# A change to a kernel

A Trainium2 kernel in raw Bass. Each change is traced through the code before it is run; then its result is given, and at the end why.

## The inputs

From the reference program:

~~~python
kernel_name = 'mk_decoder_preln_d1_seqx_r4_e66c12'
~~~

The reference program's inputs, by name, type and shape:

~~~text
x: float32 [16, 100, 512]
ctx_2048: float32 [16, 361, 512]
L0_attn_w_qkv: float32 [3072, 512]
L0_attn_w_o: float32 [512, 2048]
L0_attn_qn_g: float32 [128]
L0_attn_qn_b: float32 [128]
L0_attn_kn_g: float32 [128]
L0_attn_kn_b: float32 [128]
L0_xattn_Wq: float32 [512, 512]
L0_xattn_Wk: float32 [512, 512]
L0_xattn_Wv: float32 [512, 512]
L0_ffn_W_up: float32 [2048, 512]
L0_ffn_W_gate: float32 [2048, 512]
L0_ffn_W_down: float32 [512, 2048]
~~~

## The kernel

This version passes the check below. Parts that the changes do not touch are left out, as marked.

~~~python
from contextlib import ExitStack
import numpy as np
import concourse.bass as bass
from concourse import mybir
F32 = mybir.dt.float32
F16 = mybir.dt.float16
BF16 = mybir.dt.bfloat16
I32 = mybir.dt.int32
ALU = mybir.AluOpType
ACT = mybir.ActivationFunctionType
AX = mybir.AxisListType
NB, S, DM = 16, 100, 512
TW = 125
TL = 13
KT = DM // 128
# ... lines 16 to 22 left out
KC = 126
# ... lines 24 to 28 left out
FE = 2048
# ... lines 30 to 41 left out
UB = 4
ET = FE // 128
# ... lines 44 to 72 left out
    at = np.arange(4 * TW).reshape(4, TW).T % S
# ... lines 74 to 76 left out
def rows_of(i):
    return min(TW, NB * S - i * TW)
# ... lines 79 to 82 left out
def pieces(i):
    first, found = i * TW, []
# ... lines 85 to 88 left out
def ring(b):
    at = b * S % (2 * TW)
    first = min(S, 2 * TW - at)
# ... lines 92 to 119 left out
def unit_tiles(u):
    return range(3 * u, 3 * u + 3 if u < 3 else TL)
def unit_cols(u):
    return sum(rows_of(i) for i in unit_tiles(u))
class Steps:
    def __init__(self, eng, sem):
        self.eng, self.sem, self.n = eng, sem, 0
    def did(self, ins):
        ins.then_inc(self.sem, 1)
        self.n += 1
    def wait(self, back=0):
        self.eng.wait_ge(self.sem, self.n - back)
# ... lines 132 to 134 left out
def build(nc, x, wqkv, wo, wx, ctxt, wffn, gains, bcols, consts, rope, out):
    with ExitStack() as ctx:
        def sb(name, shape, dt=F32):
            return ctx.enter_context(nc.sbuf_tensor(name, shape, dt))
        def sem(name):
            return ctx.enter_context(nc.semaphore(name))
        xres = sb("xres", [128, TL, DM])
# ... lines 142 to 149 left out
        tub = sb("tub", [128, 2048])
        alo = sb("alo", [128, 2048])
# ... lines 152 to 154 left out
        def carver(region=arena):
            at = [0]
            def carve(shape, dt=F32):
                n = int(np.prod(shape[1:]))
                words = n * (2 if dt in (F16, BF16) else 4) // 4
                v = region[0:shape[0], at[0]:at[0] + words]
                at[0] += words
                if dt != F32:
                    v = v.bitcast(dt)
                names = "abcd"[:len(shape) - 1]
                if len(names) > 1:
                    v = v.rearrange(f"p ({' '.join(names)}) -> p {' '.join(names)}",
                                    **{k: n for k, n in zip(names[1:], shape[2:])})
                return v
            return carve
        carve = carver()
# ... lines 171 to 173 left out
        carve = carver()
        raw = [carve([128, 4, 512]) for _ in range(2)]
        ctxs = carve([128, KT, CTXP])
        ch = carve([128, KT, CTXP], F16)
        cl = carve([128, KT, CTXP], F16)
# ... lines 179 to 182 left out
        carve([128, 12288 - 4096 - 2 * CTXP * KT - 2 * TD * CTXP - 2 * (NT - TD) * NC * KP - 3 * XH * VW])
        vw.append(carve([KC, 2, XH * VW]))
# ... lines 185 to 187 left out
        carve = carver()
        xstage = [carve([128, KT, 512]) for _ in range(2)]
        carve([128, ctxs.shape[1] * CTXP * 2])
        xstage.append(carve([128, KT, 512]))
        carve = carver()
        carve([128, 2 * 6 * KT * 256])
        wstage = [stage[:, 0], stage[:, 1]] + [carve([128, KT, 512]) for _ in range(4)]
        ostage = [xres[:, 5:9], xres[:, 9:13], wstage[4], alo[:, :].rearrange("p (k n) -> p k n", k=KT)]
        fslots = [stage[:, 0], stage[:, 1]] + [wxhl[:, n * 3072:n * 3072 + 2048].rearrange("p (k n) -> p k n", k=KT)
                                               for n in range(2)]
        carve = carver(stageb)
        pTh = carve([S, H * S], F16)
        pTl = carve([S, H * S], F16)
        ah = carve([128, H, 2 * TW], F16)
        carve = carver(alo)
        al = carve([128, H, 2 * TW], F16)
        carve = carver(alo)
        oT = carve([128, NT, 2, 2 * TW])
        carve = carver(wxhl)
        xh = carve([128, KT, 4 * TW], F16)
        xl = carve([128, KT, 4 * TW], F16)
# ... lines 209 to 211 left out
        carve = carver(tub)
        tb = carve([TW, 2, 512])
        ub = carve([TW, 2, 512])
        carve = carver(tub)
# ... lines 216 to 222 stand in the diff
        osum = carve([TW, DM])
        wmid = carve([128, 4, 512], BF16)
        carve = carver(region2)
        zb = carve([TW, 5, 512])
        carve = carver(region2)
        xsq = carve([KC, 2, 512])
        xssq = carve([KC, 128])
        xrstd = [carve([KC, 128]) for _ in range(2)]
        xnw = carve([KC, 2, 128])
        oinv = carve([TW, XH])
# ... lines 233 to 245 stand in the diff
        stats = sb("stats", [TW, 6])
        mv = sb("mv", [TW, 2])
        stats3 = sb("stats3", [TW, UB, 6])
        statc3 = sb("statc3", [TW, UB, 6])
        mv3 = sb("mv3", [TW, UB, 2])
        ms3 = sb("ms3", [TW, UB])
        rs3 = sb("rs3", [TW, UB])
# ... lines 253 to 255 left out
        xn = sb("xn", [TW, DM])
# ... lines 257 to 263 left out
        vv0 = sb("vv", [S, 2, HKV * D], F16)
        early = sb("early", [128, 2048])
        carve = carver(early)
        cossin = carve([128, 4, 2 * D])
        gain = carve([128, 4 * D])
        vt = carve([TW, 2, HKV * D], F16)
        vvs = [vv0, carver(early)([S, 2, HKV * D], F16)]
        wearly = early[:, :].bitcast(BF16).rearrange("p (t k n) -> p t k n", t=2, k=4)
        wf = [wearly[:, 0], wearly[:, 1], wmid] + [wlate[:, n] for n in range(9)]
        vx += [qk0[0:KC].rearrange("p g h s -> p (g h s)")[:, NT * 2 * S:NT * 2 * S + XH * VW], vx2]
        negm = sb("negm", [S, H])
        rsum = sb("rsum", [S, H])
# ... lines 276 to 281 stand in the diff
        C = [Call[:, i * 512:(i + 1) * 512] for i in range(4)]
        def hidden_banks(u, e):
            return A if u == 0 and e == 0 else C[2 * (e % 2):2 * (e % 2) + 2]
        ld_c, ld_c2 = sem("ld_c"), sem("ld_c2")
        ld_half, ld_r, ld_b, ld_r2 = sem("ld_half"), sem("ld_r"), sem("ld_b"), sem("ld_r2")
        ld_g = sem("ld_g")
        ld_x1, ld_x2 = sem("ld_x1"), sem("ld_x2")
        ld_x0 = sem("ld_x0")
        ld_v = [sem(f"ld_v{n}") for n in range(2)]
        ld_x = sem("ld_x")
        ld_w = [sem(f"ld_w{j}") for j in range(10)]
        ld_wx = [sem(f"ld_wx{j}") for j in range(3)]
        d_tab = sem("d_tab")
        pe_cen, a_cen, d_cen, a_whi, d_wlo = sem("pe_cen"), sem("a_cen"), sem("d_cen"), sem("a_whi"), sem("d_wlo")
        d_step = sem("d_step")
        PER = dict(pe_xT=1, pe_qk=5, pe_v=1, pe_zT=5, pe_s=4, pe_pT=4, pe_av=4, pe_o=1,
# ... lines 298 to 300 left out
                   pe_xT2=1, pe_q=1, pe_qT=1, pe_proj=6, pe_T=1, pe_sc=6, pe_pv=4, pe_oT=2,
                   a_ctx=1, a_x2=1, a_sqq=1, a_sq2=3, a_v2=3, a_T=1, a_e=6, a_o=4, a_abs=3,
                   d_xn2=1, d_ctx=1, d_x2=1, d_ssqq=1, d_ssq2=3, d_rstd2=1, d_qT=1, d_on=2, d_x2out=2,
# ... lines 304 to 310 stand in the diff
                if n[0] == who:
                    eng.sem_inc(sig[n], PER[n])
        def count(name, b, n):
            return sig[name], (b + 1) * PER[name] + n
        def staged(j):
            if j < 6:
                return wstage[j], ld_w[j], 16
            if j < 10:
                return ostage[j - 6], ld_w[j], 16
# ... lines 320 to 326 stand in the diff
        def written(c, b):
            return kw[c], 4 * 16 * sum(c < 2 or not short(n) for n in range(1, b + 1))
        FIRST_UNITS = {1: 1, 3: 2, 4: 3}
# ... lines 330 to 332 left out
        d_warm, a_ws, g_wlo, a_z = sem("d_warm"), sem("a_ws"), sem("g_wlo"), sem("a_z")
        g_hl, d_hl = sem("g_hl"), sem("d_hl")
        ld_f = [sem(f"ld_f{j}") for j in range(4)]
        def fstaged(n):
            slot, turn = SLOTS[n], SLOTS[:n + 1].count(SLOTS[n])
# ... lines 338 to 343 stand in the diff
            for t in range(i + 1):
                for b, _, _, _ in pieces(t):
                    n[b % 2] += 16
            return list(zip(ld_v, n))
        def landed_batch(b):
            return ld_v[b % 2], 16 * sum(c == b or (c < b and c % 2 == b % 2) for t in range(TL) for c, _, _, _ in pieces(t))
        @block.sync
        def _(sp):
            sp.dma_start(xres[:, 0, :], x[:, 0, :]).then_inc(ld_x0, 16)
# ... lines 353 to 356 left out
            for j in range(1, 6):
                dst, loaded, _ = staged(j)
# ... lines 359 to 362 left out
                elif j == 2:
                    sp.dma_start(cst[:, C_COST:C_END], consts[:, C_COST:C_END]).then_inc(ld_c2, 16)
                    sp.dma_start(bcol[:], bcols).then_inc(ld_b, 16)
                elif j == 3:
                    sp.dma_start(cossin[:, 1], rope[:, 1]).then_inc(ld_r, 16)
                elif j == 4:
                    sp.dma_start(xres[:, 1:3, :], x[:, 1:3, :]).then_inc(ld_x1, 16)
            sp.dma_start(cossin[:, 2:4], rope[:, 2:4]).then_inc(ld_r2, 16)
            for j in range(6, 10):
                if j == 8:
                    sp.dma_start(xres[:, 3:5, :], x[:, 3:5, :]).then_inc(ld_x, 16)
                    sp.wait_ge(pe_cen, 10)
                dst, loaded, _ = staged(j)
                sp.dma_start(dst, wo[:, W_GROUP[j]]).then_inc(loaded, 16)
            sp.wait_ge(d_tab, 10)
            for i in range(TL):
# ... lines 379 to 382 left out
                if i == 1:
                    sp.wait_ge(g_wlo, 3)
                    sp.wait_ge(d_wlo, 2)
                    sp.dma_start(xres[:, 5:TL, :], x[:, 5:TL, :]).then_inc(ld_x2, 16)
            sp.wait_ge(*count("pe_qk", TL - 1, 5))
            sp.wait_ge(*count("pe_v", TL - 1, 1))
            for j in range(3):
                dst, loaded, _ = staged(10 + j)
# ... lines 391 to 399 left out
            def tile(n):
                dst, loaded, _ = fstaged(n)
                sp.dma_start(dst, wffn[:, 4 * (n % 3) + n // 3]).then_inc(loaded, 16)
            def keys_out(b, c):
                sp.wait_ge(*count("d_kt", b, c + 1))
                for n in range(4):
                    block = slice(32 * n, 32 * n + 32)
# ... lines 407 to 410 left out
                    sp.dma_start(dst, kts[block, c].rearrange("j (t r i) -> j t r i", t=NT - TD, r=4)).then_inc(kw[c], 16)
# ... lines 412 to 430 left out
            sp.wait_ge(*count("d_x1", TL - 1, 1))
            for b in range(NB - 2):
# ... lines 433 to 444 left out
                elif b == NB // 2 + 3:
# ... lines 446 to 448 left out
            for n in range(3, 12):
                if n < 5:
                    sp.wait_ge(d_tern, 2 * (n - 1))
                elif n < 7:
                    sp.wait_ge(*count("pe_proj", NB - 1, 6))
                else:
                    sp.wait_ge(d_tern, 2 * (n - 3))
# ... lines 456 to 466 stand in the diff
            credit(pool, "g")
            def w_of(i, j):
# ... lines 469 to 486 left out
            def normed(b, par):
                pool.wait_ge(*count("d_rstd2", b, 1))
                q = [(rows_of(q_tile(b)), 3, "g_qn")] if q_tile(b) is not None else []
                last = 1 if short(b) else 2
                for rows, slot, done in [(KC, 0, "g_kn"), (KC, 1, "g_kn")] + q + [(KC, 2, "g_kn")][0:last - 1]:
                    r = xrstd[par][0:rows, slot * XH:(slot + 1) * XH].unsqueeze(2).broadcast_to([rows, XH, XD])
                    t = raw[par][0:rows, slot].rearrange("p (h d) -> p h d", h=XH)
                    pool.tensor_tensor(t, t, r, ALU.mult).then_inc(sig[done], 2 if slot == 1 and last == 1 else 1)
            def ones(v):
                pool.memset(v[:, :, XD:VW], 1.0).then_inc(g_ones, 1)
            def members(b):
# ... lines 498 to 500 left out
                pool.tensor_copy(vx[b % 3].rearrange("p (h v) -> p h v", h=XH)[:, :, XD:VW],
                                 cst[0:KC, at:at + 1].unsqueeze(2).broadcast_to([KC, XH, 1])).then_inc(sig["g_m"], 1)
            def w_lo(j, nth):
                dst, hi = (wql[:, j], wqh[:, j]) if j < 6 else (wohl[:, W_GROUP[j], 1], wohl[:, W_GROUP[j], 0])
                pool.wait_ge(a_ws, nth)
                pool.tensor_tensor(dst.rearrange("p k n -> p (k n)"), staged(j)[0].rearrange("p k n -> p (k n)"),
                                   hi.rearrange("p k n -> p (k n)"), ALU.subtract).then_inc(g_wlo, 1)
# ... lines 508 to 515 left out
            def turn(b):
# ... lines 517 to 522 left out
                for (i, j), more in zip(new, (1, 1, 1, 1, 0)):
                    w_of(i, j)
                    for _ in range(more):
# ... lines 526 to 546 left out
            members(0)
            members(1)
            normed(0, 0)
# ... lines 550 to 555 stand in the diff
                    members(b + 2)
                if b == NB // 2:
                    pool.wait_ge(d_fsc, 1)
# ... lines 559 to 563 left out
            for e in range(ET):
# ... lines 565 to 567 left out
                pool.tensor_tensor(hl[e % 2][:, 0:n], hd[e % 2][:, 0:n], hh[e % 2][:, 0:n], ALU.subtract)\
                    .then_inc(g_hl, 1)
        @block.scalar
        def _(act):
            credit(act, "a")
            def w_centred(j, half):
                act.wait_ge(pe_cen, 2 * j + half + 1)
                act.activation(wqh[:, j, 2 * half:2 * half + 2],
                               Call[:, half * 1024:half * 1024 + 1024].rearrange("p (k n) -> p k n", k=2),
                               ACT.Copy, scale=SW).then_inc(a_cen, 1)
            def w_hi(j):
# ... lines 579 to 582 left out
                elif 8 <= j < 10:
                    act.wait_ge(g_wlo, {8: 1, 9: 2}[j])
                elif j == 10:
                    act.wait_ge(*count("d_u", TL - 1, 5))
                dst = wqh[:, j] if j < 6 else wohl[:, W_GROUP[j], 0] if j < 10 else wxh[:, j - 10]
                act.activation(dst, src, ACT.Copy, scale=SW).then_inc(a_whi, 1)
            def w_scaled(j):
                act.activation(staged(j)[0], staged(j)[0], ACT.Copy, scale=SW).then_inc(a_ws, 1)
            def z_part(i, j):
                act.wait_ge(*count("d_rstd", i, 1))
                act.wait_ge(*count("g_w", i, j + 1))
                for h in range(4):
                    z = zb[:, j, h * D:(h + 1) * D]
                    ins = act.activation(z, z, ACT.Copy, scale=rstd[:, 4 * j + h:4 * j + h + 1])
# ... lines 597 to 613 left out
            def v_of(i):
# ... lines 615 to 619 left out
                act.activation(vt[0:n, 0], A[1][0:n, :], ACT.Copy, scale=SV / (SX * SW)).then_inc(sig["a_v"], 1)
# ... lines 621 to 644 left out
            def ctx_hi(b):
                act.wait_ge(ld_ctx, (b + 1) * 16)
                act.wait_ge(*count("pe_proj", b - 1, 6))
                act.activation(ch, ctxs, ACT.Copy, scale=SX).then_inc(sig["a_ctx"], 1)
            def x2_hi(i, bank):
                n, at = rows_of(i), i % 4 * TW
                act.wait_ge(*count("pe_xT2", i, 1))
                if i >= 4:
                    act.wait_ge(*count("pe_q", i - 4, 1))
                elif i == 0:
                    act.wait_ge(*count("g_w", TL - 1, 5))
                act.activation(x2h[:, :, at:at + n], bank[:, 0:KT * n].rearrange("p (k s) -> p k s", k=KT), ACT.Copy)\
                   .then_inc(sig["a_x2"], 1)
            def keep_q(i, par):
                rows = rows_of(i)
                act.wait_ge(*count("pe_q", i, 1))
# ... lines 661 to 663 left out
                act.activation(sq[0:rows, 0], A[par][0:rows, :], ACT.Square).then_inc(sig["a_sqq"], 1)
# ... lines 665 to 676 left out
            def values(b, c, par):
                last = c == (1 if short(b) else 2)
# ... lines 679 to 691 left out
                ins.then_inc(sig["a_v2"], 2 if last and c == 1 else 1)
            def keys_back(b, t):
# ... lines 694 to 697 left out
                ins = act.activation(kT0[:, b % 2, t, 0:whole], B[0][:, 0:whole], ACT.Copy)
                if b < NB - 1:
                    act.wait_ge(*count("pe_sc", b - 1, T_UNITS[t]))
                    ins = act.activation(kT0[:, 1 - b % 2, t, 2 * KC + own:CTXP], B[0][:, tail + own:tail + KC], ACT.Copy)
                ins.then_inc(sig["a_T"], 1)
            def first_keys_back(t):
                act.wait_ge(pe_T0, t + 1 - TD)
                own = own_rows(0)
                act.activation(kTd[:, 0, t - TD].rearrange("p (c n) -> p c n", c=NC)[:, :, 0:KC],
                               B[0][:, 0:CTXP].rearrange("p (c n) -> p c n", c=NC), ACT.Copy)
                act.activation(kTd[:, 1, t - TD, 2 * KP + own:2 * KP + KC], B[0][:, 2 * KC + own:CTXP], ACT.Copy)\
# ... lines 709 to 718 left out
            def out_back(b, t):
# ... lines 720 to 722 left out
                for at, lo, hi in ring(b):
                    ins = act.activation(oT[:, t, :, at:at + hi - lo],
                                         B[1][:, 0:2 * S].rearrange("p (f s) -> p f s", f=2)[:, :, lo:hi], ACT.Copy)
# ... lines 726 to 728 left out
                    act.wait_ge(ld_f[s % 2], (s - s % 2) * 8 + 16)
                act.activation(stage[:, s % 2, w], stage[:, s % 2, w], ACT.Abs, accum_out=asum[:, w, s, :])\
                   .then_inc(sig["a_abs"], 1)
# ... lines 732 to 741 stand in the diff
            for j in range(5):
                if j < 4:
                    for half in range(2):
# ... lines 745 to 748 left out
                elif j == 2:
                    w_scaled(5)
                elif j == 4:
# ... lines 752 to 801 left out
            act.wait_ge(*count("pe_zT", TL - 1, 5))
# ... lines 803 to 816 left out
            act.wait_ge(*count("pe_o", TL - 1, 1))
            exp2(0, 0)
            keep_q(1, 1)
            def turn(b, par, end):
# ... lines 821 to 856 left out
                if end < 2:
# ... lines 858 to 861 left out
                if end == 2:
                    act.activation(fsc[:, 15:16], cst[:, C_ONE:C_ONE + 1], ACT.Silu)
                if end < 1:
                    ctx_hi(b + 2)
                if end < 2:
# ... lines 867 to 875 left out
            def silu(u, e):
                act.wait_ge(*count("pe_up", u, e + 1))
                if e >= 2:
                    act.wait_ge(*count("d_hd", u, e - 1))
                else:
                    act.wait_ge(*count("d_hd", u - 1, 15 + e))
                n = unit_cols(u)
                act.activation(sg[e % 2][:, 0:n], hidden_banks(u, e)[0][:, 0:n], ACT.Silu, scale=fsc[:, 6:7])\
                   .then_inc(sig["a_sg"], 1)
            def hidden_hi(u, e):
                act.wait_ge(*count("d_hd", u, e + 1))
                if e >= 2:
                    act.wait_ge(*count("pe_dn", u, e - 1))
                elif e == 1:
                    act.wait_ge(*count("pe_y", unit_tiles(u - 1)[-1], 1))
                else:
                    act.wait_ge(*count("pe_dn", u - 1, 15))
# ... lines 893 to 909 stand in the diff
        @block.vector
        def _(dve):
            credit(dve, "d")
# ... lines 913 to 926 left out
            def row_stats(i, var):
                n = rows_of(i)
                st.chain(dve.bn_stats(stats[0:n], xres[0:n, i, :]))
# ... lines 930 to 932 left out
            def normed(i, rs):
                n = rows_of(i)
                dve.wait_ge(*count("pe_xT", i - 1, 1))
                dve.tensor_scalar(xn[0:n], xres[0:n, i, :], mv[0:n, 0:1], rs[0:n], ALU.subtract, ALU.mult)\
                   .then_inc(sig["d_xn"], 1)
            def x_lo(i, bank):
                n, at = rows_of(i), i % 4 * TW
                dve.wait_ge(*count("a_xhi", i, 1))
                dve.tensor_tensor(xl[:, :, at:at + n], bank[:, 0:KT * n].rearrange("p (k s) -> p k s", k=KT),
                                  xh[:, :, at:at + n], ALU.subtract).then_inc(sig["d_xlo"], 1)
# ... lines 943 to 1001 left out
            def p_lo(b, g, bank):
                dve.wait_ge(*count("a_pT", b, g + 1))
                dve.scalar_tensor_tensor(pTl[:, g * 400:(g + 1) * 400], bank[0:S, 0:400], SP,
                                         pTh[:, g * 400:(g + 1) * 400], ALU.mult, ALU.subtract).then_inc(sig["d_pT"], 1)
            def v_lo(i):
                n = rows_of(i)
                dve.wait_ge(*count("a_v", i, 1))
                dve.scalar_tensor_tensor(vt[0:n, 1], A[1][0:n, :], SV / (SX * SW), vt[0:n, 0],
                                         ALU.mult, ALU.subtract).then_inc(sig["d_v"], 1)
# ... lines 1011 to 1042 left out
            def x2_lo(i, bank):
                n, at = rows_of(i), i % 4 * TW
                dve.wait_ge(*count("a_x2", i, 1))
                dve.tensor_tensor(x2l[:, :, at:at + n], bank[:, 0:KT * n].rearrange("p (k s) -> p k s", k=KT),
                                  x2h[:, :, at:at + n], ALU.subtract).then_inc(sig["d_x2"], 1)
            def square_sums_q(i):
                rows = rows_of(i)
# ... lines 1050 to 1098 left out
            def scales3():
                dve.wait_ge(g_sum, 1)
                st.chain(dve.tensor_scalar(fsc[:, 3:6], fsc[:, 3:6], 1.0 / (FE * DM), 1e-8, ALU.mult, ALU.add))
# ... lines 1102 to 1108 left out
            def ternary(n, half):
                src, loaded, count = fstaged(n)
                cols = slice(half * 1024, half * 1024 + 1024)
# ... lines 1112 to 1115 left out
                dve.scalar_tensor_tensor(t, w, fsc[:, 12 + n % 3:13 + n % 3], t, ALU.is_lt, ALU.subtract)\
                   .then_inc(d_tern, 1)
            def row_stats3(u, rows):
                for r in rows:
                    i = unit_tiles(u)[r]
                    n = rows_of(i)
                    st.did(dve.bn_stats(stats3[0:n, r], xres[0:n, i, :]))
            def scales3_part(u, part):
                t = len(unit_tiles(u))
                if part > 0:
                    if part == 1:
                        rsqrt_start(rs3[:, 0:t], ms3[:, 0:t])
                    st.chain(rsqrt_step(rs3[:, 0:t], ms3[:, 0:t], t))
                    return
                st.wait()
                st.did(dve.tensor_copy(statc3[:, 0:t], stats3[:, 0:t]))
                for r in range(t):
                    n = rows_of(unit_tiles(u)[r])
                    st.did(dve.bn_aggr(mv3[0:n, r], stats3[0:n, r]))
                st.wait()
                st.chain(dve.tensor_scalar(ms3[:, 0:t], mv3[:, 0:t, 1], EPS_LN, SX ** -2, ALU.add, ALU.mult))
            def row_scales3(u):
                for part in range(4):
                    scales3_part(u, part)
# ... lines 1140 to 1156 stand in the diff
                o = B[0][0:n, :].rearrange("p (h v) -> p h v", h=XH // 2)
                inv = oinv[0:n, half * 16:half * 16 + 16]
                new = osum[0:n, half * 256:half * 256 + 256]
# ... lines 1160 to 1163 left out
                old = xres[0:n, i, half * 256:half * 256 + 256]
# ... lines 1165 to 1185 left out
            def w_centred_lo(j, half):
                dve.wait_ge(a_cen, 2 * j + half + 1)
                dve.scalar_tensor_tensor(wql[:, j, 2 * half:2 * half + 2].rearrange("p k n -> p (k n)"),
                                         Call[:, half * 1024:half * 1024 + 1024], SW,
                                         wqh[:, j, 2 * half:2 * half + 2].rearrange("p k n -> p (k n)"),
                                         ALU.mult, ALU.subtract).then_inc(d_cen, 1)
# ... lines 1192 to 1235 left out
            def next_normed(b):
                if next_x(b) is not None:
                    normed(next_x(b), rstd[:, 20:21])
                else:
                    dve.wait_ge(*count("pe_xT", TL - 1, 1))
# ... lines 1241 to 1329 left out
            dve.wait_ge(*count("pe_zT", TL - 1, 5))
# ... lines 1331 to 1347 left out
            dve.sem_inc(sig["d_kt"], 3)
            x2_lo(1, B[0])
            square_sums_q(1)
            def turn(b, par, end):
# ... lines 1352 to 1387 left out
                if end == 1:
                    dve.wait_ge(*count("d_x2out", unit_tiles(0)[-1], 2))
# ... lines 1390 to 1401 left out
                if end < 2 and q_tile(b + 1) is not None:
                    queries_back(q_tile(b + 1))
                if end == 1:
                    for r in range(len(unit_tiles(0))):
                        normed3(0, r)
                if end < 1:
# ... lines 1408 to 1412 left out
            def hidden(u, e):
                dve.wait_ge(*count("a_sg", u, e + 1))
                if e >= 2:
                    dve.wait_ge(*count("a_hh", u, e - 1))
                else:
                    dve.wait_ge(*count("a_hh", u - 1, 15 + e))
                if u == 0 and e >= 2:
                    dve.wait_ge(g_hl, e - 1)
                elif u == 1 and e < 2:
                    dve.wait_ge(g_hl, 15 + e)
                elif u > 0:
                    dve.wait_ge(d_hl, 16 * (u - 1) + e - 1)
                n = unit_cols(u)
                dve.scalar_tensor_tensor(hd[e % 2][:, 0:n], hidden_banks(u, e)[1][:, 0:n], fsc[:, 7:8], sg[e % 2][:, 0:n],
                                         ALU.mult, ALU.mult).then_inc(sig["d_hd"], 1)
            def hidden_lo(u, e):
# ... lines 1429 to 1431 left out
                elif e == 1:
                    dve.wait_ge(*count("pe_y", unit_tiles(u - 1)[-1], 1))
# ... lines 1434 to 1436 left out
                dve.tensor_tensor(hl[e % 2][:, 0:n], hd[e % 2][:, 0:n], hh[e % 2][:, 0:n], ALU.subtract).then_inc(d_hl, 1)
            def add_ffn(u):
                for r, i in enumerate(unit_tiles(u)):
                    n = rows_of(i)
                    dve.wait_ge(*count("pe_y", i, 1))
# ... lines 1442 to 1458 stand in the diff
                        ternary(6 + e // 2, e % 2)
                    if last:
# ... lines 1461 to 1479 stand in the diff
                unit(u, first=u == 0, last=u == UB - 1)
            add_ffn(UB - 1)
        @block.tensor
        def _(pe):
            credit(pe, "p")
            ident = cst[0:128, C_ID:C_ID + 128]
            def centre(j, half):
# ... lines 1487 to 1493 left out
                for k in (2 * half, 2 * half + 1):
                    for h in range(4):
                        ins = pe.matmul(C[k][:, h * D:(h + 1) * D], src[:, h, k * 128:(k + 1) * 128],
                                        cst[:, C_CEN:C_CEN + D], start=True, stop=True)
                ins.then_inc(pe_cen, 1)
            def x_turn(i, bank):
                n = rows_of(i)
                pe.wait_ge(*count("d_xn", i, 1))
                for k in range(KT):
                    ins = pe.transpose(bank[:, k * n:(k + 1) * n], xn[0:n, k * 128:(k + 1) * 128], ident[0:n, 0:n])
                ins.then_inc(sig["pe_xT"], 1)
            def project(i, j):
                m, at, n = rows_of(i), i % 4 * TW, 0
                for xp, wp in ((xh, wqh), (xh, wql), (xl, wqh)):
                    for k in range(KT):
# ... lines 1509 to 1512 left out
            def values_of(i):
                m, at, n = rows_of(i), i % 4 * TW, 0
                for xp, wp in ((xh, wqh), (xh, wql), (xl, wqh)):
                    for k in range(KT):
# ... lines 1517 to 1574 left out
            def project_q(i, par):
# ... lines 1576 to 1581 left out
                ins.then_inc(sig["pe_q"], 1)
# ... lines 1583 to 1639 left out
            def attend2(b, t, par):
                pe.wait_ge(*count("a_e", b, T_UNITS[t]))
                if t == 0:
                    pe.wait_ge(*count("a_v2", b, 3))
                    pe.wait_ge(*count("g_m", b, 1))
# ... lines 1645 to 1647 left out
                for g in range(2):
                    for c in range(NC):
                        for j in range(4):
                            h = 4 * g + j
                            at = (t * HT + h) * VW
                            rows = own_rows(b) if c == 1 and short(b) else KC
# ... lines 1654 to 1663 left out
            def x3_turn(u, r, bank):
                i = unit_tiles(u)[r]
                n = rows_of(i)
                pe.wait_ge(*count("d_xn3", i, 1))
                if r >= 2:
                    pe.wait_ge(*count("d_x3", i - 2, 1))
                for k in range(KT):
                    ins = pe.transpose(bank[:, k * n:(k + 1) * n], xn3[r][0:n, k * 128:(k + 1) * 128], ident[0:n, 0:n])
                ins.then_inc(sig["pe_xT3"], 1)
# ... lines 1673 to 1797 left out
            pe.wait_ge(*count("d_x1", TL - 3, 1))
            def between(g):
                if g == 1:
                    pe.wait_ge(*count("d_v", TL - 1, 1))
# ... lines 1802 to 1807 left out
            pe.wait_ge(*count("d_x1", TL - 2, 1))
# ... lines 1809 to 1836 left out
            pe.wait_ge(*count("d_x1", TL - 1, 1))
            pe.wait_ge(*count("a_v2", 0, 2))
            project_q(1, 1)
            pe.wait_ge(g_ones, 2)
            def ahead(b):
                return x2_tile(b) is None and o2_tile(b) is not None and b + 2 < NB
            def turn(b, par, end):
# ... lines 1844 to 1875 left out
                else:
                    x3_turn(0, 2, A[0])
                scores2(b, 4)
                if end < 2:
# ... lines 1880 to 1885 left out
                if end < 2:
# ... lines 1887 to 1896 left out
                if end < 2:
                    scores2(b + 1, 0)
                else:
                    up_gate(0, 0, True)
                attend2(b, 3, par)
                if end == 2:
                    pe.wait_ge(*count("a_e", b, NU))
                    up_gate(0, 1, True)
# ... lines 1905 to 1908 left out
                if end < 2:
# ... lines 1910 to 1913 left out
                    project2(b + 2, 1, par)
            def up_gate(u, e, first=False):
                if e == 0:
# ... lines 1917 to 1928 stand in the diff
                                            part[:, k, 0:cols], start=(n == 0), stop=(n == 7))
                            n += 1
                ins.then_inc(sig["pe_up"], 1)
            def down(u, e, first=False):
# ... lines 1933 to 1937 left out
                if first and e % 4 == 0:
                    pe.wait_ge(d_tern, 2 * (3 * (e // 4) + 3))
                for r, i in enumerate(unit_tiles(u)):
                    n = rows_of(i)
                    if e == 0 and u > 0 and r < len(unit_tiles(u - 1)):
                        pe.wait_ge(*count("d_y", unit_tiles(u - 1)[r], 1))
                    for part in (hh, hl):
                        ins = pe.matmul((A + B)[r][0:n, :], part[e % 2][:, r * TW:r * TW + n], wf[3 * (e // 4) + 2][:, e % 4, :],
                                        start=(e == 0 and part is hh), stop=(e == ET - 1 and part is hl))
                    if e == ET - 1:
                        ins.then_inc(sig["pe_y"], 1)
# ... lines 1949 to 1966 stand in the diff
            pe.wait_ge(*count("a_o", NB - 1, NT))
            pe.wait_ge(*count("d_on", TL - 1, 2))
            for u in range(UB):
                unit(u, first=u == 0, last=u == UB - 1)
def kernel(**inputs):
# ... lines 1972 to 1975 left out
    tiles = lambda w: w.T.reshape(w.shape[1] // 128, 128, w.shape[0]).transpose(1, 0, 2)
    wqkv = f["L0_attn_w_qkv"]
    q, k, v = wqkv[:H * D], wqkv[H * D:(H + HKV) * D], wqkv[(H + HKV) * D:]
    heads = np.concatenate([k, q]).reshape(5, 4, D, DM).transpose(2, 0, 1, 3)
    wqkv = np.concatenate([heads, tiles(v)[:, None]], 1)
    wo = tiles(f["L0_attn_w_o"]).reshape(128, 4, 4, DM)
    wkv = np.concatenate([f["L0_xattn_Wk"], f["L0_xattn_Wv"]])
    wx = tiles(np.concatenate([f["L0_xattn_Wq"], wkv[0::2], wkv[1::2]]))
    wx = wx.reshape(128, KT, 3, 512).transpose(0, 2, 1, 3)
    tokens = np.zeros((token_tiles(NB - 1) * KC, DM), np.float32)
    tokens[:NB * CTX] = f["ctx_2048"].reshape(NB * CTX, DM)
    ctxt = np.zeros((NB, 128, KT, CTXP), np.float32)
    for b in range(NB):
        at, end = first_tile(b) * KC, token_tiles(b) * KC
        ctxt[b, :, :, :end - at] = tokens[at:end].T.reshape(KT, 128, end - at).transpose(1, 0, 2)
    updown = [tiles(f["L0_ffn_" + n]).reshape(128, KT, 4, 512).transpose(0, 2, 1, 3) for n in ("W_up", "W_gate")]
    wffn = np.concatenate(updown + [tiles(f["L0_ffn_W_down"]).reshape(128, 4, 4, DM)], 1)
# ... lines 1993 to 1997 left out
    full = (TL - 1) * TW
    xs, last = f["x"].reshape(NB * S, DM), np.zeros((128, 1, DM), np.float32)
    last[:NB * S - full, 0] = xs[full:]
    tiled = np.zeros((128, TL - 1, DM), np.float32)
    tiled[:TW] = xs[:full].reshape(TL - 1, TW, DM).transpose(1, 0, 2)
    arrays = {
        "x": np.concatenate([tiled, last], 1), "wqkv": wqkv, "wo": wo, "wx": wx, "ctxt": ctxt, "wffn": wffn, "gains": gains, "bcols": bcols,
# ... lines 2005 to 2013 left out
~~~

## The check

Each version is built for the chip and then run in the instruction-level simulator with its race detector on. The run must end, and the outputs must be finite and agree with the reference within bounds. A version can fail by a data race, a semaphore race, a deadlock, NaN or inf, wrong values, a read of memory that it has not written, or a refusal by the build. The simulator fills memory that was never written with NaN and refuses most reads of bytes that still belong to an earlier tile. The race detector takes semaphore waits and drains, with what follows from them, as order. Queue order serves between TensorE's matmuls and transposes, except in the row-tile case below; on another engine it does not order a compute instruction's write after an earlier compute instruction's read, whatever the distance. It also counts as data races, when nothing orders them, two engines on one PSUM bank and 32-partition quadrant, reads included; two matmuls from different row tiles of one tiling mode into one bank and quadrant; and two Pool instructions in which different Q7 cores both read or both write the same 16 partitions, the cores being counted from each operand's start partition. A wait on an engine's compute instruction covers its earlier compute instructions. Most reads of SBUF or PSUM bytes last written under another tensor's name are refused, padding included.

## Change 1, to the kernel above

~~~diff
--- before.py
+++ after.py
@@ -216,7 +216,7 @@
         x2h = carve([128, KT, 4 * TW], F16)
         x2l = carve([128, KT, 4 * TW], F16)
         carve = carver(tub)
-        xn3 = [carve([TW, DM]) for _ in range(4)]
+        xn3 = [carve([128, DM]) for _ in range(4)]
         carve = carver(region3)
         pr = carve([S, H * S])
         carve = carver(region3)
@@ -233,13 +233,17 @@
         qm1 = carve([128, NT, 2, S])
         carve = carver()
         UC = unit_cols(3)
-        fh = carve([128, KT, UC], F16)
-        fl = carve([128, KT, UC], F16)
+        fh = [carve([128, KT, UC], F16)]
+        fl = [carve([128, KT, UC], F16)]
         sg = [carve([128, UC]) for _ in range(2)]
         hd = [carve([128, UC]) for _ in range(2)]
         hh = [carve([128, UC + 1], F16) for _ in range(2)]
         hl = [carve([128, UC + 1], F16) for _ in range(2)]
         wlate = carve([128, 9, 4, 512], BF16)
+        fh.append(carve([128, KT, UC], F16))
+        fl.append(carve([128, KT, UC], F16))
+        xf = carve([128, 4, KT, TW])
+        xts = carver(alo)([128, 4, DM])
         asum = sb("asum", [128, 3, NB, 1])
         fsc = sb("fsc", [128, 16])
         statc = sb("statc", [TW, 6])
@@ -276,6 +280,7 @@
         rinv = sb("rinv", [S, H])
         kd01 = nc.dram_tensor("keys01", (2, 128, NT - TD, 2, KP), F32).ap()
         kd2 = nc.dram_tensor("keys2", (2, 128, NT - TD, KP), F32).ap()
+        xd = nc.dram_tensor("rows", (4, 128, KT, 128), F32).ap()
         A = [ctx.enter_context(nc.psum_tensor(f"A{i}", [128, 512], F32)) for i in range(2)]
         B = [ctx.enter_context(nc.psum_tensor(f"B{i}", [128, 512], F32)) for i in range(2)]
         Call = ctx.enter_context(nc.psum_tensor("C", [128, 4 * 512], F32))
@@ -304,7 +309,7 @@
                    d_kt=3,
                    g_qn=1, g_kn=3, g_m=1,
                    pe_xT3=1, pe_up=16, pe_dn=15, pe_y=1, a_x3=1, a_sg=16, a_hh=16,
-                   d_xn3=1, d_x3=1, d_hd=16, d_y=1)
+                   d_xn3=1, d_xt=1, d_x3=1, d_hd=16, d_y=1)
         sig = {n: sem(n) for n in PER}
         def credit(eng, who):
             for n in PER:
@@ -320,7 +325,8 @@
             return xstage[j - 10], ld_wx[j - 10], 16
         W_GROUP = {6: 0, 7: 1, 8: 3, 9: 2}
         ld_ctx, g_zero, st_y = sem("ld_ctx"), sem("g_zero"), sem("st_y")
-        g_ones = sem("g_ones")
+        g_ones, g_tail = sem("g_ones"), sem("g_tail")
+        xw, xr = [sem(f"xw{n}") for n in range(4)], [sem(f"xr{n}") for n in range(4)]
         pe_T0, a_T0 = sem("pe_T0"), sem("a_T0")
         kw = [sem(f"kw{c}") for c in range(NC)]
         kr01, kr2, krx = sem("kr01"), sem("kr2"), sem("krx")
@@ -338,6 +344,8 @@
             return fslots[slot], ld_f[slot], 16 * (turn + (NB // 2 if slot < 2 else 0))
         g_sum, d_fsc, d_tern = sem("g_sum"), sem("d_fsc"), sem("d_tern")
         T_UNITS = (2, 3, 5, 6)
+        def halves_at(u):
+            return 12 if u == 0 else 10
         block = ctx.enter_context(nc.Block())
         def landed_values(i):
             n = [0, 0]
@@ -456,11 +464,31 @@
                 tile(n)
                 if n == 3:
                     keys_in(NB - 1)
-            for i in range(TL):
-                sp.wait_ge(*count("d_y", i, 1))
-                at, most = i * TW, rows_of(i) // 16 * 16
-                sp.dma_start(out[at:at + most], xres[0:most, i, :]).then_inc(st_y, 16)
-                sp.dma_start(out[at + most:at + rows_of(i)], xres[most:rows_of(i), i, :]).then_inc(st_y, 16)
+            def rows_out(u, r):
+                sp.wait_ge(*count("d_xt", unit_tiles(u)[r], 1))
+                for n in range(4):
+                    block = slice(32 * n, 32 * n + 32)
+                    sp.dma_start(xd[r].rearrange("(q j) k n -> j k q n", q=4)[:, :, :, block],
+                                 xts[block, r].rearrange("j (k q i) -> j k q i", k=KT, q=4)).then_inc(xw[r], 16)
+            def rows_in(u, r):
+                n = rows_of(unit_tiles(u)[r])
+                sp.wait_ge(xw[r], 64 * (u if r < 3 else 1))
+                if u > 1 and r < 3:
+                    sp.wait_ge(*count("d_x3", unit_tiles(u - 1)[r], 1))
+                sp.dma_start(xf[:, r, :, 0:n], xd[r][:, :, 0:n]).then_inc(xr[r], 16)
+            for u in range(UB):
+                if u + 1 < UB:
+                    last = len(unit_tiles(u + 1)) - 1
+                    for r in range(last + 1):
+                        rows_out(u + 1, r)
+                        if r > 0:
+                            rows_in(u + 1, r - 1)
+                    rows_in(u + 1, last)
+                for i in unit_tiles(u):
+                    sp.wait_ge(*count("d_y", i, 1))
+                    at, most = i * TW, rows_of(i) // 16 * 16
+                    sp.dma_start(out[at:at + most], xres[0:most, i, :]).then_inc(st_y, 16)
+                    sp.dma_start(out[at + most:at + rows_of(i)], xres[most:rows_of(i), i, :]).then_inc(st_y, 16)
             sp.wait_ge(st_y, 2 * 16 * TL)
         @block.gpsimd
         def _(pool):
@@ -550,6 +578,11 @@
             pool.wait_ge(*count("pe_o", TL - 1, 1))
             ones(vw[1].rearrange("p c (h v) -> p (c h) v", h=XH))
             def turn(b, par, end):
+                if end == 1:
+                    pool.wait_ge(*count("pe_q", TL - 1, 1))
+                    pool.wait_ge(*count("g_m", NB - 1, 1))
+                    pool.memset(tub[96:128], 0.0).then_inc(g_tail, 1)
+                    pool.wait_ge(g_tail, 1)
                 if end < 2:
                     normed(b + 1, 1 - par)
                 if b < NB - 2:
@@ -732,10 +765,15 @@
             def x3_hi(u, r, bank):
                 i = unit_tiles(u)[r]
                 n = rows_of(i)
-                act.wait_ge(*count("pe_xT3", i, 1))
-                act.wait_ge(*count("pe_up", u - 1, 16))
-                act.activation(fh[:, :, r * TW:r * TW + n], bank[:, 0:KT * n].rearrange("p (k s) -> p k s", k=KT),
-                               ACT.Copy).then_inc(sig["a_x3"], 1)
+                if u == 0:
+                    act.wait_ge(*count("pe_xT3", i, 1))
+                    turned = bank[:, 0:KT * n].rearrange("p (k s) -> p k s", k=KT)
+                else:
+                    act.wait_ge(xr[r], 16 * (u if r < 3 else 1))
+                    turned = xf[:, r, :, 0:n]
+                if u > 1:
+                    act.wait_ge(*count("pe_up", u - 2, 16))
+                act.activation(fh[u % 2][:, :, r * TW:r * TW + n], turned, ACT.Copy).then_inc(sig["a_x3"], 1)
             w_centred(0, 0)
             x_hi(0, A[1])
             w_centred(0, 1)
@@ -893,17 +931,16 @@
                 n = unit_cols(u)
                 act.activation(hh[e % 2][:, 0:n], hd[e % 2][:, 0:n], ACT.Copy).then_inc(sig["a_hh"], 1)
             def unit(u, last=False):
-                silu(u, 0)
+                if u == 0:
+                    silu(0, 0)
                 for e in range(ET):
                     hidden_hi(u, e)
                     if e + 1 < ET:
                         silu(u, e + 1)
-                    if e == ET - 2 and not last:
-                        x3_hi(u + 1, 0, C[0])
-                        x3_hi(u + 1, 1, C[1])
-                if not last:
-                    for r in range(2, len(unit_tiles(u + 1))):
-                        x3_hi(u + 1, r, C[r - 2])
+                    elif not last:
+                        silu(u + 1, 0)
+                    if not last and 0 <= e - halves_at(u) < len(unit_tiles(u + 1)):
+                        x3_hi(u + 1, e - halves_at(u), None)
             act.wait_ge(*count("pe_pv", NB - 1, 4))
             for u in range(UB):
                 unit(u, last=u == UB - 1)
@@ -1140,17 +1177,26 @@
             def normed3(u, r):
                 i = unit_tiles(u)[r]
                 n = rows_of(i)
-                if u > 0:
-                    dve.wait_ge(*count("pe_xT3", unit_tiles(u - 1)[-1], 1))
+                if u == 0:
+                    dve.wait_ge(g_tail, 1)
+                elif u == 1:
+                    dve.wait_ge(*count("pe_xT3", unit_tiles(0)[-1], 1))
+                elif u > 1:
+                    dve.wait_ge(*count("d_xt", unit_tiles(u - 1)[-1], 1))
                 dve.tensor_scalar(xn3[r][0:n], xres[0:n, i, :], mv3[0:n, r, 0:1], rs3[0:n, r:r + 1],
                                   ALU.subtract, ALU.mult).then_inc(sig["d_xn3"], 1)
+            def turn_rows(u, r):
+                dve.wait_ge(*count("d_xn3", unit_tiles(u)[r], 1))
+                if u > 1 and r < 3:
+                    dve.wait_ge(xw[r], 64 * (u - 1))
+                dve.transpose(xts[:, r], xn3[r]).then_inc(sig["d_xt"], 1)
             def x3_lo(u, r, bank):
                 i = unit_tiles(u)[r]
                 n = rows_of(i)
                 dve.wait_ge(*count("a_x3", i, 1))
-                dve.tensor_tensor(fl[:, :, r * TW:r * TW + n],
-                                  bank[:, 0:KT * n].rearrange("p (k s) -> p k s", k=KT),
-                                  fh[:, :, r * TW:r * TW + n], ALU.subtract).then_inc(sig["d_x3"], 1)
+                turned = xf[:, r, :, 0:n] if u else bank[:, 0:KT * n].rearrange("p (k s) -> p k s", k=KT)
+                dve.tensor_tensor(fl[u % 2][:, :, r * TW:r * TW + n], turned,
+                                  fh[u % 2][:, :, r * TW:r * TW + n], ALU.subtract).then_inc(sig["d_x3"], 1)
             def add_cross(i, half):
                 n = rows_of(i)
                 dve.wait_ge(*count("pe_oT", i, half + 1))
@@ -1442,17 +1488,18 @@
                     dve.scalar_tensor_tensor(xres[0:n, i, :], (A + B)[r][0:n, :], fsc[0:n, 8:9],
                                              xres[0:n, i, :], ALU.mult, ALU.add).then_inc(sig["d_y"], 1)
             def unit(u, first=False, last=False):
-                if not first:
-                    add_ffn(u - 1)
-                    hidden(u, 0)
                 tiles = [] if last else range(len(unit_tiles(u + 1)))
+                if first:
+                    dve.sem_inc(sig["d_xt"], len(unit_tiles(0)))
                 for e in range(ET):
                     if not first:
                         hidden_lo(u, e)
-                    if e == ET - 1 and not first and not last:
-                        x3_lo(u + 1, 1, C[1])
+                    if e == 0 and not first:
+                        add_ffn(u - 1)
                     if e + 1 < ET:
                         hidden(u, e + 1)
+                    elif not last:
+                        hidden(u + 1, 0)
                     if first and e < 12:
                         if e == 0:
                             ternary(5, 1)
@@ -1461,19 +1508,18 @@
                         continue
                     if first and e in (1, 3, 5):
                         row_stats3(u + 1, (e // 2,))
-                    elif not first and e in (3, 6):
-                        row_stats3(u + 1, (0, 1) if e == 3 else tiles[2:])
-                    elif 9 <= e <= 12:
-                        scales3_part(u + 1, e - 9)
-                    if e == 13:
+                    elif not first and e in (1, 2):
+                        row_stats3(u + 1, (0, 1) if e == 1 else tiles[2:])
+                    scales = e - (6 if first else 3)
+                    if 0 <= scales < 4:
+                        scales3_part(u + 1, scales)
+                    if scales == 3:
                         for r in tiles:
                             normed3(u + 1, r)
-                    elif e == ET - 2:
-                        x3_lo(u + 1, 0, C[0])
-                        if first:
-                            x3_lo(u + 1, 1, C[1])
-                for r in tiles[2:]:
-                    x3_lo(u + 1, r, C[r - 2])
+                    if scales - 4 in tiles:
+                        turn_rows(u + 1, scales - 4)
+                    if e - halves_at(u) in tiles:
+                        x3_lo(u + 1, e - halves_at(u), None)
             for b in range(NB):
                 turn(b, b % 2, max(0, b - NB + 3))
             for u in range(UB):
@@ -1917,12 +1963,14 @@
                     pe.wait_ge(*count("d_x3", unit_tiles(u)[-1], 1))
                 if e >= 2:
                     pe.wait_ge(*count("d_hd", u, e - 1))
+                elif u > 0:
+                    pe.wait_ge(*count("d_hd", u - 1, 15 + e))
                 if first and e % 4 == 0:
                     pe.wait_ge(d_tern, 2 * (3 * (e // 4) + 2))
                 cols = unit_cols(u)
                 for half in range(2):
                     n = 0
-                    for part in (fh, fl):
+                    for part in (fh[u % 2], fl[u % 2]):
                         for k in range(KT):
                             ins = pe.matmul(hidden_banks(u, e)[half][:, 0:cols],
                                             wf[3 * (e // 4) + half][:, k, (e % 4) * 128:(e % 4 + 1) * 128],
@@ -1949,18 +1997,12 @@
                 if e < ET - 1:
                     ins.then_inc(sig["pe_dn"], 1)
             def unit(u, first=False, last=False):
-                if not first:
-                    up_gate(u, 0)
                 for e in range(ET):
-                    if e + 1 < ET and not (first and e == 0):
-                        up_gate(u, e + 1, first)
-                    if not last and e == ET - 2:
-                        pe.wait_ge(*count("d_hd", u, ET - 1))
-                        x3_turn(u + 1, 0, C[0])
-                        x3_turn(u + 1, 1, C[1])
-                    elif not last and e == ET - 1:
-                        for r in range(2, len(unit_tiles(u + 1))):
-                            x3_turn(u + 1, r, C[r - 2])
+                    if e + 1 < ET:
+                        if not (first and e == 0):
+                            up_gate(u, e + 1, first)
+                    elif not last:
+                        up_gate(u + 1, 0)
                     down(u, e, first)
             for b in range(NB):
                 turn(b, b % 2, max(0, b - NB + 3))
~~~

### Trace

1. The diff in order.
 - `xn3` grows to 128 partitions of `tub`.
 - `fh`, `fl` become two-entry lists. The second pair and `xf` follow `wlate` in the arena; `xts` lies on `alo`.
 - New DRAM `xd`; new semaphores `d_xt`, `g_tail`, `xw[4]`, `xr[4]`; new `halves_at`.
 - Sync gains `rows_out` and `rows_in`, with the output stores interleaved.
 - Pool zeroes `tub[96:128]` in the turn with `end == 1`.
 - Scalar: `x3_hi` reads `xf` for u > 0, and `silu(u + 1, 0)` moves to e = 15.
 - Vector: `turn_rows` is added, `add_ffn` moves after `hidden_lo(u, 0)`, statistics move earlier, and `hidden(u + 1, 0)` moves to e = 15.
 - Tensor: later-unit transposes go, `up_gate(u + 1, 0)` precedes `down(u, 15)`, and a `d_hd` wait is added.

2. Space. UC = 475. In words, `fh` and `fl` take 950 each, `sg` 950, `hd` 950, `hh` 476, `hl` 476 and `wlate` 9216, ending at 13968. The second pair ends at 15868, and `xf` (4·4·125 = 2000) at 17868. `wstage` carves 12288 + 4·2048 = 20480 words from the same arena, so it fits. `xts` is 2048 words, exactly `alo`, and `xn3` is exactly `tub`.

3. Is each byte of `xn3` written before the full 128-partition transpose? `normed3` writes rows 0..124, or 0..99 for tile 12 in slot 3. The memset writes rows 96..127 over all 2048 words. Rows 125..127 and slot 3's rows 100..127 stay zero. `normed3(0, r)` waits `g_tail`, so the later Vector write to rows 96..124 is ordered. Closed.

4. Does the memset hit live `x2h`/`x2l`? Pool waits `count("pe_q", TL - 1, 1)`, the last query projection; its inputs imply the last `x2` writes. Could that wait hang? The following `normed(15)` already waits `d_rstd2` for batch 15, whose queries are tile 12. Nothing Pool issues later feeds that projection on the printed lines.

5. Pool core ownership: the memset starts at partition 96, the others at 0. The Trainium skill's GPSIMD page says successive Pool instructions do not synchronise the cores. Before the memset Pool waits `g_m` of batch 15, incremented by `members(15)` in turn 13, which comes after `normed(14)`. After it comes `wait_ge(g_tail, 1)`. Both sides are fenced.

6. Layout. A 32×32 block transpose gives xts[32a+j, 32b+i] = token 32a+i, feature 32b+j. With b = 4k+q, the DMA source `j (k q i)` reads column 128k+32q+i. The destination `(q j) k n` is partition 32q+j, chunk k, token 32a+i. That is feature 128k+32q+j, as `fh` needs. The four blocks fill all 128 tokens before `rows_in` reads n = 125 or 100. Values match.

7. `d_xt` counts. Credit 1 plus `sem_inc` 3 gives 4. Tile 3's transpose makes 5, and `count("d_xt", 3, 1)` = 5. Tile 12 gives 14, and its wait is 14.

8. `xts` reuse: `turn_rows(2, r)` waits `xw[r]` ≥ 64 and unit 3 waits 128, full totals of four DMAs per trip. The next four start only after `d_xt`, so increments of different trips never mix. Slot 3 is used once, with 64 and 16 waited.

9. Does `rows_out(2, 0)` overwrite `xd[0]` while `rows_in(1, 0)` reads it? Scalar waited `xr[0]` ≥ 16 for `x3_hi(1, 0)`, Vector waited `a_x3` in `x3_lo(1, 0)`, and only then did `turn_rows(2, 0)`. The chain orders it. For `xf`, `rows_in(2, 0)` waits `d_x3` of tile 3, which follows both readers.

10. First writes to `alo`: `add_cross` waits both `pe_oT` halves on Vector before the first `turn_rows`, so the `oT` reads are over. `fh[1]` and `xf` overlay older arena bytes. Scalar has waited `pe_pv` of batch 15; Vector by e = 10 has waited `a_sg` and `g_hl`. Lines 185-187, which carve more there, are left out, but attention users are finished by these waits.

11. Unit 0 on Vector: statistics at e = 1, 3, 5; scales at 6..9; normalising at 9; transposes at 10, 11, 12; `x3_lo` at 12, 13, 14. Scalar's `x3_hi` is at 12..14. Unit 2: statistics at 1, 2; scales at 3..6; transposes at 7..10; halves at 10..13. Each precedes `up_gate(u + 1, 0)` at e = 15, which waits `d_x3` of the last tile.

12. Reuse of `xn3`: unit 1 waits tile 2's `pe_xT3`; units 2 and 3 wait the previous unit's last `d_xt`. `turn_rows` itself waits `d_xn3`. `pe_xT3` is no longer raised after tile 2, and the printed waits ask no more.

13. `fh` reuse: `x3_hi(2)` waits `pe_up` of unit 0 at 16, and `x3_lo` inherits this through `a_x3`. For unit 1 the pair is fresh.

14. PSUM: `up_gate(u + 1, 0)` writes C[0:2], last read at e = 14. It waits `count("d_hd", u, 15)`, so hidden 14 is done, and its Silu with it. e = 1 waits 16 for C[2:4]. That replaces the wait removed with `x3_turn`.

15. Could the turnover deadlock? Vector does `hidden_lo(u,15)` (for u > 0), `hidden(u+1,0)`, `hidden_lo(u+1,0)`, `add_ffn(u)`, `hidden(u+1,1)`. Scalar does `hidden_hi(u,15)`, `silu(u+1,0)`, `hidden_hi(u+1,0)`, `silu(u+1,1)`. Tensor does `up_gate(u+1,0)`, `down(u,15)`, `up_gate(u+1,1)`, `down(u+1,0)`, the last waiting `d_y`. `add_ffn(u)` needs only `pe_y` from `down(u,15)`, whose halves are ready. `hidden(1,0)` waits `g_hl` 15 and `hidden(2,0)` waits `d_hl` 15, both already issued. No cycle.

16. Sync order: the last `tile(11)` waits `d_tern` 16, reached at e = 3 of unit 0, before tile 3's `d_xt` at e = 10. `rows_out(2, 0)` stands behind `d_y` of tiles 0..2, raised at e = 0 of unit 1, before its transpose at e = 7. Progress holds.

17. Statistics buffers: `rs3` is rewritten after `turn_rows` waited `d_xn3`; unit 0's earlier reads are covered by the `st` waits. `xres` of unit u+1 was final before.

18. Every examined access has a closing wait. The riskiest is the DRAM round trip through `xd[r]`, closed by `xw` totals, and by `xr` through `a_x3` for reuse. Left-out arena carves leave a small doubt. The forecast is a pass.

Verdict before the run: it passes the check (chance of passing: 82 in 100).

### Result

The version passed the check. It also gave the right result on a Trainium2 chip.

## Why change 1 passed

A near version failed with a data race:

~~~text
RaceCondition: Serialization hazard (Pool instruction with Q7 core 6 writing SBUF partitions 96-111 then Pool instruction with Q7 core 0 writing SBUF partitions 96-111): the earlier instruction is Pool instruction #277 and engine Pool is only synchronized with Pool instructions through #276 when the current instruction issues; two Q7 cores both reading, or both writing, the same 16 SBUF partitions at the same time can corrupt data and hang the Pool engine (seen on trn2 hardware). Make the Pool engine wait for the earlier instruction's completion before it issues the current one.
Earlier instruction:
[cut]
~~~

From that version to this one:

~~~diff
--- before.py
+++ after.py
@@ -581,5 +581,7 @@
                 if end == 1:
                     pool.wait_ge(*count("pe_q", TL - 1, 1))
+                    pool.wait_ge(*count("g_m", NB - 1, 1))
                     pool.memset(tub[96:128], 0.0).then_inc(g_tail, 1)
+                    pool.wait_ge(g_tail, 1)
                 if end < 2:
                     normed(b + 1, 1 - par)
~~~

The easiest place to break is the new Pool `memset(tub[96:128], 0.0)`. Its operand starts at partition 96, so Q7 core 0 writes 96-111. An operand that starts at partition 0 gives those partitions to core 6, as `members` does with `vx[b % 3]` and `normed` with its `raw` rows. In turn 13 Pool issues `normed(14)` and then `members(15)`. In turn 14 (`end == 1`) the memset follows, and then `normed(15)`.

`pool.wait_ge(*count("g_m", NB - 1, 1))` waits for the copy in `members(15)` and, by the rule of the check, for Pool's earlier instructions. The near version lacked it. Its message names a core 6 write of 96-111, then a core 0 write, with Pool synchronised only through #276. Instruction #277 is likely the `members(15)` copy, since the wait added for it sufficed.

`pool.wait_ge(g_tail, 1)` fences the other side, the memset against `normed(15)`. No run removed that line alone.

The deciding rule is stated in the message. The Trainium skill's GPSIMD page gives its ground: consecutive Pool instructions are no barrier between Q7 cores.

The same zeros give rows 125..127, and rows 100..127 of slot 3, a writer before the 128-partition `dve.transpose`. `dve.wait_ge(g_tail, 1)` orders them before `normed3`.

The trace in hindsight. The forecast was right. Step 5 decided it: it set the start at partition 96 against the start at 0, put `members(15)` after `normed(14)`, and found both fences. 

Step 4 rested on left-out lines: `q_tile` and the other users of `tub` are not printed. Step 10 named its unseen arena carves. Step 5 also took unseen Pool lines of the turn as harmless. The pass settles these doubts for the simulator: it found no hang at the `pe_q` wait and no race or foreign-name read in `alo`, `xf` or the second `fh`/`fl` pair. The chip run gave the right result.

To carry over. When a change adds a Pool instruction whose operand starts at another partition than its neighbours', recount the Q7 cores from each start and look for a completion wait both before and after it.
